# A change to a kernel

A Trainium2 kernel in raw Bass. Each change is traced through the code before it is run; then its result is given, and at the end why.

## The inputs

From the reference program:

~~~python
kernel_name = 'mk_decoder_preln_d2_seqx_r8_73dbb5'
~~~

The reference program's inputs, by name, type and shape:

~~~text
x: float32 [16, 56, 256]
ctx_2048: float32 [16, 1500, 256]
mask_BxSx4224_bf0: bool [16, 56, 528]
L0_attn_W_qkv: float32 [8192, 256]
L0_attn_W_z: float32 [4096, 256]
L0_attn_W_b: float32 [32, 256]
L0_attn_W_a: float32 [32, 256]
L0_attn_conv_w: float32 [8192, 4]
L0_attn_dt_bias: float32 [32]
L0_attn_A_log: float32 [32]
L0_attn_norm_w: float32 [128]
L0_attn_W_out: float32 [256, 4096]
L0_xattn_wq: float32 [256, 256]
L0_xattn_wk: float32 [256, 256]
L0_xattn_wv: float32 [256, 256]
L0_xattn_wo: float32 [256, 256]
L0_ffn_gate_w: float32 [8, 256]
L0_ffn_w1: float32 [8, 512, 256]
L0_ffn_w2: float32 [8, 256, 512]
L0_ffn_w3: float32 [8, 512, 256]
L1_attn_Wq: float32 [256, 256]
L1_attn_bq: float32 [256]
L1_attn_Wk: float32 [128, 256]
L1_attn_bk: float32 [128]
L1_attn_Wv: float32 [128, 256]
L1_attn_bv: float32 [128]
L1_attn_Wo: float32 [256, 256]
L1_attn_bo: float32 [256]
L1_attn_rand_matrix: float32 [8, 16]
L1_xattn_Wq: float32 [256, 2048]
L1_xattn_Wk: float32 [256, 512]
L1_xattn_Wv: float32 [256, 512]
L1_xattn_Wo: float32 [2048, 256]
L1_xattn_q_norm_w: float32 [128]
L1_xattn_k_norm_w: float32 [128]
L1_ffn_W_r: float32 [8, 256]
L1_ffn_b_r: float32 [8]
L1_ffn_W1: float32 [1024, 256]
L1_ffn_b1: float32 [1024]
L1_ffn_W2: float32 [256, 1024]
L1_ffn_b2: float32 [256]
L1_ffn_A1: float32 [8, 8, 256]
L1_ffn_B1: float32 [8, 1024, 8]
L1_ffn_A2: float32 [8, 8, 1024]
L1_ffn_B2: float32 [8, 256, 8]
~~~

## The kernel

This version passes the check below. Parts that the changes do not touch are left out, as marked.

~~~python
from collections import namedtuple
from contextlib import ExitStack
import numpy as np
import concourse.bass as bass
from concourse import mybir
F32 = mybir.dt.float32
F32R = mybir.dt.float32r
ALU = mybir.AluOpType
ACT = mybir.ActivationFunctionType
AX = mybir.AxisListType
BATCH, SEQ, HID = 16, 56, 256
PAIRS = BATCH // 2
PT = 2 * SEQ
TOK = BATCH * SEQ
HALF = TOK // 2
HPAIRS = PAIRS // 2
CC = HID // 128
BANK = 512
SPLIT_TERMS = ((0, 0), (0, 1), (1, 0))
NK, DK, NV, KC = 16, 128, 32, 4
VPK = NV // NK
GROUPS = 4
GK = NK // GROUPS
GV = GK * VPK
SYS = PAIRS * GV
UNITS = PAIRS * GV // 4
BLK = SEQ // 2
CTX, KT = 1500, 125
NKT = CTX // KT
KS = 500
NKS = CTX // KS
E0, F0 = 8, 512
ECUTS = TOK // 128
ETILES, WSLOTS, EROW = 2 * ECUTS + E0 - 1, 4, HID + 1
E1, R1, F1 = 8, 8, 1024
LSCALE = 2.0
AH, AHKV, AD = 16, 8, 16
AF = AD // 2
QKH = AH + AHKV
# ... lines 40 to 48 stand in the diff
def sem(nc, ctx, name):
    handle = nc.alloc_semaphore(name)
    ctx.callback(nc.clear_and_free_semaphores, [handle])
    return handle
def sems(nc, ctx, tag, names, pairs="", slots=""):
    ctx.callback(nc.all_engine_barrier)
    found = [sem(nc, ctx, f"{tag}_{n}") for n in names.split()]
    found += [[sem(nc, ctx, f"{tag}_{n}{j}") for j in range(2)] for n in pairs.split()]
    found += [[sem(nc, ctx, f"{tag}_{n}{j}") for j in range(ContextValues.SLOTS)] for n in slots.split()]
    return namedtuple("Semaphores", f"{names} {pairs} {slots}")(*found)
def load_constants(nc, k, t):
    with ExitStack() as ctx:
        s = sems(nc, ctx, "init", "loaded filled")
        block = ctx.enter_context(nc.Block())
        @block.sync
        def _(sp):
            sp.dma_start(k.x[:], t["x"].rearrange("(p q) d -> q p d", q=PT)).then_inc(s.loaded, 16)
            sp.dma_start(k.ident[:], t["ident"]).then_inc(s.loaded, 16)
            sp.wait_ge(s.loaded, 32)
        @block.gpsimd
        def _(pool):
            nc.gpsimd.memset(k.ones[:], 1.0).then_inc(s.filled, 1)
            nc.gpsimd.memset(k.minus_half[:], -0.5).then_inc(s.filled, 1)
            nc.gpsimd.memset(k.half[:], 0.5).then_inc(s.filled, 1)
            nc.gpsimd.memset(k.eps6[:], 1e-6).then_inc(s.filled, 1)
            pool.wait_ge(s.filled, 4)
def store_result(nc, k, out):
    with ExitStack() as ctx:
        s = sems(nc, ctx, "end", "stored")
        block = ctx.enter_context(nc.Block())
        @block.sync
        def _(sp):
            sp.dma_start(out.rearrange("(p q) d -> q p d", q=PT), k.x[:]).then_inc(s.stored, 16)
            sp.wait_ge(s.stored, 16)
def layernorm(nc, k, tag, loads, early=(), keep=None):
    with ExitStack() as ctx:
        stats = sb(nc, ctx, f"{tag}_stats", [PT, PAIRS, 6])
        meanvar = sb(nc, ctx, f"{tag}_meanvar", [PT, PAIRS, 2])
        vareps = sb(nc, ctx, f"{tag}_vareps", [PT, PAIRS])
        rstd = sb(nc, ctx, f"{tag}_rstd", [PT, PAIRS])
        xn = keep if keep is not None else sb(nc, ctx, f"{tag}_xn", [PT, PAIRS, HID])
        ps = pb(nc, ctx, f"{tag}_ps", 4)
        s = sems(nc, ctx, tag, "loaded stats meanvar var_ready rstd_ready xn_ready turned copied")
        block = ctx.enter_context(nc.Block())
        @block.sync
        def _(sp):
            for dst, src in loads:
                sp.dma_start(dst, src).then_inc(s.loaded, 16)
            for dst, src, landed in early:
                sp.dma_start(dst, src).then_inc(landed, 16)
            sp.wait_ge(s.loaded, 16 * len(loads))
        @block.vector
        def _(dve):
            for p in range(PAIRS):
                nc.vector.bn_stats(stats[:, p, :], k.x[:, p, :]).then_inc(s.stats, 1)
            for p in range(PAIRS):
                dve.wait_ge(s.stats, p + 1)
                nc.vector.bn_aggr(meanvar[:, p, :], stats[:, p, :]).then_inc(s.meanvar, 1)
            dve.wait_ge(s.meanvar, PAIRS)
            nc.vector.tensor_scalar_add(vareps[:], meanvar[:, :, 1], 1e-5).then_inc(s.var_ready, 1)
            dve.wait_ge(s.rstd_ready, 1)
            for p in range(PAIRS):
                nc.vector.tensor_scalar(xn[:, p, :], k.x[:, p, :], meanvar[:, p, 0:1], rstd[:, p:p + 1],
                                        ALU.subtract, ALU.mult).then_inc(s.xn_ready, 1)
            for b in (1, 3):
                dve.wait_ge(s.turned, b + 1)
                nc.vector.tensor_copy(k.xnT[:, b % CC, (b // CC) * HALF:(b // CC + 1) * HALF],
                                      ps[:, b, 0:HALF]).then_inc(s.copied, 1)
        @block.gpsimd
        def _(pool):
            pool.wait_ge(s.var_ready, 1)
            nc.gpsimd.tensor_tensor(rstd[:], vareps[:], k.minus_half[0:PT, 0:PAIRS], ALU.pow)\
                .then_inc(s.rstd_ready, 1)
        @block.tensor
        def _(pe):
            for b in range(4):
                pe.wait_ge(s.xn_ready, HPAIRS * (b // CC + 1))
                for p in range(HPAIRS):
                    last = nc.tensor.transpose(ps[:, b, p * PT:(p + 1) * PT],
# ... lines 128 to 131 left out
        def _(act):
            for b in (0, 2):
                act.wait_ge(s.turned, b + 1)
                nc.scalar.copy(k.xnT[:, b % CC, (b // CC) * HALF:(b // CC + 1) * HALF],
# ... lines 136 to 139 left out
def gdn_gates(nc, k, t, gdn):
    with ExitStack() as ctx:
# ... lines 142 to 155 left out
        ps = pb(nc, ctx, "gg_ps", 1)
# ... lines 157 to 160 left out
        def _(pe):
            for p in range(PAIRS):
                for c in range(CC):
                    last = nc.tensor.matmul(psv[:, p, :], k.xnT[:, c, p * PT:(p + 1) * PT], wba[:, c, :],
# ... lines 165 to 197 left out
def gdn_project(nc, k, t, grp, s, ctx):
# ... lines 199 to 206 left out
    proj = pb(nc, ctx, "gp_proj", 4)
    psk = pb(nc, ctx, "gp_psk", 2)
    psv = pb(nc, ctx, "gp_psv", 2)
# ... lines 210 to 223 left out
    def _(pe):
        def project(h, n, q):
# ... lines 226 to 228 left out
            for c in range(CC):
                last = nc.tensor.matmul(proj[:, q % 4, 0:HALF], wt[h % 2][:, q // 2, c, :],
                                        k.xnT[:, c, (q % 2) * HALF:(q % 2 + 1) * HALF],
# ... lines 232 to 293 left out
    def _(dve):
        def convolve(h, n, tile):
            dve.wait_ge(s.evac, 8 * n + 2 * tile + 2)
            dst = conv[:, h % 2, tile, :].rearrange("c (b t) -> c b t", t=SEQ)
            for tap in range(KC - 1):
                if tap:
                    dve.wait_ge(s.conv_step, STEPS * n + 2 * tile + tap)
                done = s.conv_done if tap == KC - 2 else s.conv_step
# ... lines 302 to 304 left out
        def norms(h, n):
            dve.wait_ge(s.ssq, n + 1)
            dve.wait_ge(s.roots, 2 * n)
# ... lines 308 to 310 left out
            nc.vector.reciprocal(k.rnk2[:, h, :], nsq[:, 0, :]).then_inc(s.rnk2, 1)
# ... lines 312 to 317 left out
                                        k.kqmask[:].unsqueeze(1).broadcast_to([PT, 2, 2 * PT]),
                                        ALU.mult).then_inc(s.gm_done, 1)
        def values(h, n, tiles):
            dve.wait_ge(s.roots, 2 * n + 2)
            for q in tiles:
                dve.wait_ge(s.v_turned[h % 2], 4 * (grp * 2 + h // 2) + q + 1)
                nc.vector.tensor_tensor(k.v[:, h * VPK + q // 2, (q % 2) * HPAIRS:(q % 2 + 1) * HPAIRS, :],
                                        psv[0:PT, q % 2, :].rearrange("q (p d) -> q p d", p=HPAIRS),
                                        nk[:, (q % 2) * HPAIRS:(q % 2 + 1) * HPAIRS].unsqueeze(2)
                                        .broadcast_to([PT, HPAIRS, 128]), ALU.mult).then_inc(s.v_done, 1)
        nc.vector.memset(raw[:, :, :, 0:KC - 1], 0.0).then_inc(s.padded, 1)
        dve.wait_ge(s.padded, grp + 1)
        for new, old, n in heads():
            for part in range(4):
                if old is not None:
                    if part == 0:
                        norms(old, n - 1)
                    if part < 2:
                        mask(old, n - 1, (2 * part, 2 * part + 1))
                    else:
                        values(old, n - 1, (2 * part - 4, 2 * part - 3))
                if new is not None:
                    convolve(new, n, part)
    @block.gpsimd
    def _(pool):
        for new, old, n in heads():
            if old is not None:
                pool.wait_ge(s.nsq_ready, n)
                pool.wait_ge(s.v_done, 4 * (n - 1))
                nc.gpsimd.tensor_tensor(nk[:], nsq[:, 0, :], k.half[0:PT, 0:PAIRS], ALU.pow).then_inc(s.roots, 1)
                nc.gpsimd.tensor_tensor(k.rnq[:, old, :], nsq[:, 1, :], k.minus_half[0:PT, 0:PAIRS],
                                        ALU.pow).then_inc(s.roots, 1)
            if new is not None:
                pool.wait_ge(s.ssq, n)
                for which in range(2):
                    pool.wait_ge(s.conv_done, 4 * n + which + 1)
                    nc.gpsimd.tensor_tensor(sq[:, which, :], conv[:, new % 2, which, :], conv[:, new % 2, which, :],
                                            ALU.mult).then_inc(s.squared, 1)
class ContextValues:
    SLOTS = 3
    def __init__(self, nc, k, t, s, ctx, tag, ps, first, tiles_before):
        self.nc, self.k, self.t, self.s, self.ps = nc, k, t, s, ps
        self.first, self.first_piece, self.before = *first, tiles_before
        self.w = sb(nc, ctx, f"{tag}_wv", [128, CC, XKV * XD])
        self.raw = sb(nc, ctx, f"{tag}_vraw", [128, self.SLOTS, CC, 256])
        self.stage = sb(nc, ctx, f"{tag}_vstage", [128, 2, XKV * XD])
    def load_weights(self, sp):
        sp.dma_start(self.w[:], self.t["x_wv"]).then_inc(self.s.v_w, 16)
    def load(self, act, y):
        if y >= self.SLOTS:
            act.wait_ge(self.s.v_ps, self.before + 2 * (y - self.SLOTS + 1))
        act.dma_start(self.raw[:, y % self.SLOTS], self.t["c_pieces"][self.first_piece + y]).then_inc(self.s.v_raw[y % self.SLOTS], 16)
    def product(self, pe, x, uses_before):
        y = x // 2
        slot = y % self.SLOTS
        if x % 2 == 0:
            pe.wait_ge(self.s.v_raw[slot], uses_before * 16 + 16 * (y // self.SLOTS + 1))
        if x >= 2:
            pe.wait_ge(self.s.v_staged, self.before + x - 1)
        for c in range(CC):
            last = self.nc.tensor.matmul(self.ps[:, x % 2, :], self.raw[:, slot, c, x % 2 * KT:x % 2 * KT + 128],
                                         self.w[:, c, :], start=(c == 0), stop=(c == CC - 1))
        last.then_inc(self.s.v_ps, 1)
    def evict(self, act, x, tiles):
        act.wait_ge(self.s.v_ps, self.before + x + 1)
        if x >= 2:
            act.wait_ge(self.s.v_out[x % 2], self.before * 8 + 16 * (x // 2))
        self.nc.scalar.copy(self.stage[:, x % 2, :], self.ps[:, x % 2, :]).then_inc(self.s.v_staged, 1)
        act.wait_ge(self.s.v_staged, self.before + x + 1)
        act.dma_start(self.k.values_hbm[self.first + x], self.stage[:, x % 2, :])\
            .then_inc(self.s.v_out[x % 2], 16)
        if x % 2 and x // 2 + self.SLOTS < tiles // 2:
            self.load(act, x // 2 + self.SLOTS)
    def finish(self, eng, tiles):
        for j in range(2):
            eng.wait_ge(self.s.v_out[j], self.before * 8 + 8 * tiles)
def gdn_systems_and_solve(nc, k, t, grp, s, ctx):
    cs = sb(nc, ctx, "gs_cs", [PT, PAIRS, GV])
    wz = k.shared[:, 0:CC * 512].rearrange("c (k n) -> c k n", k=CC)
# ... lines 397 to 411 stand in the diff
        return grp * UNITS + u + 1
    def return_systems(eng, half):
        eng.wait_ge(s.t_out[half], 16 * (grp + 1))
        eng.wait_ge(s.zeroed, grp + 1)
        for b in range(2):
            r0 = half * SEQ + b * BLK
            eng.dma_start(k.tt[r0:r0 + BLK, :, r0:r0 + BLK],
                          k.scratch_t[half, b].rearrange("m r c -> r m c")).then_inc(s.t_in, 16)
    @block.sync
    def _(sp):
        made.load_weights(sp)
        sp.dma_start(wz, t["gdn_wz"][grp][:, :, 0:512]).then_inc(s.wz_in, 16)
        CHUNK = PAIRS // 4
        for part in range(4):
            for j in range(2):
                sp.wait_ge(s.apt[j], 4 * PAIRS * grp + 4 * CHUNK * (part + 1))
            m = slice(part * CHUNK * GV, (part + 1) * CHUNK * GV)
            for half in range(2):
                for b in range(2):
                    r0 = half * SEQ + b * BLK
                    sp.dma_start(k.scratch_a[half, b, m].rearrange("m r c -> r m c"),
                                 k.apt[r0:r0 + BLK, 0, m, r0:r0 + BLK]).then_inc(s.a_out, 16)
        sp.wait_ge(s.a_out, 256 * (grp + 1))
        for half in range(2):
            sp.dma_start(flat(asys[half * SYS:(half + 1) * SYS]),
                         k.scratch_a[half].rearrange("b m r c -> m b (r c)")).then_inc(s.a_in, 16)
        sp.wait_ge(s.z, upto(PAIRS - 1))
        sp.dma_start(wz, t["gdn_wz"][grp][:, :, 512:1024]).then_inc(s.wz_in, 16)
        sp.wait_ge(s.solved, (BLK - 1) * (grp + 1))
        for half in range(2):
            sp.dma_start(k.scratch_t[half].rearrange("b m r c -> m b (r c)"),
                         flat(tsys[half * SYS:(half + 1) * SYS])).then_inc(s.t_out[half], 16)
        return_systems(sp, 0)
    @block.gpsimd
    def _(pool):
        with pool.Fori(0, PAIRS) as p:
            for j in range(2):
                pool.wait_ge(s.emm[j], grp * PAIRS + p)
                nc.gpsimd.tensor_tensor(urhs[:, j], k.upto[:].unsqueeze(1).broadcast_to([PT, 4, PT]),
                                        k.logdecay[:, p, bass.ds(grp * GV + j * 4, 4)].unsqueeze(2)
                                        .broadcast_to([PT, 4, PT]), ALU.mult).then_inc(s.u_ready[j], 1)
        nc.gpsimd.memset(tsys[:], 0.0).then_inc(s.t_zero, 1)
        pool.wait_ge(s.t_zero, 2 * grp + 1)
        for j in range(2):
            pool.wait_ge(s.apt[j], 4 * PAIRS * (grp + 1))
        ones = k.ones[0:2 * SYS, 0:2 * BLK].rearrange("m (b r) -> m b r", b=2)
        nc.gpsimd.tensor_tensor(flat(tsys[:])[:, :, 0:BLK * BLK:BLK + 1], ones, ones, ALU.mult).then_inc(s.t_zero, 1)
        nc.gpsimd.memset(k.gmtt[:], 0.0).then_inc(s.zeroed, 1)
        made.finish(pool, TILES)
        pool.wait_ge(s.t_in, 64 * (grp + 1))
    @block.tensor
    def _(pe):
        for p in range(PAIRS):
            for j in range(2):
                pe.wait_ge(s.u_ready[j], grp * PAIRS + p + 1)
                pe.wait_ge(s.dec_ready[j], grp * PAIRS + p)
                nc.tensor.matmul(ps_e[0:PT, j, 0:4 * PT], k.after[:], urhs[:, j], start=True, stop=True)\
                    .then_inc(s.emm[j], 1)
            if p == 0:
                pe.wait_ge(s.v_w, 16 * grp + 16)
            made.product(pe, p, grp * (TILES // 2 // made.SLOTS))
        for q in range(2):
# ... lines 474 to 483 stand in the diff
                made.product(pe, x, grp * (TILES // 2 // made.SLOTS))
    @block.scalar
    def _(act):
        for y in range(made.SLOTS):
            made.load(act, y)
        for p in range(PAIRS):
            for j in range(2):
                act.wait_ge(s.emm[j], grp * PAIRS + p + 1)
                act.wait_ge(s.apt[j], 4 * (grp * PAIRS + p))
                nc.scalar.activation(dec[j][:, :, 1:], ps_e[0:PT, j, 0:4 * PT].rearrange("q (v w) -> q v w", v=4),
                                     ACT.Exp).then_inc(s.dec_ready[j], 1)
            made.evict(act, p, TILES)
        for q in range(2):
# ... lines 497 to 503 stand in the diff
    @block.vector
    def _(dve):
        nc.vector.memset(dec[0][:, :, 0:1], 1.0).then_inc(s.lead, 1)
        nc.vector.memset(dec[1][:, :, 0:1], 1.0).then_inc(s.lead, 1)
        nc.vector.tensor_tensor(cs[:].rearrange("q p (h e) -> q p h e", e=VPK),
                                k.beta[:, :, bass.ds(grp * GV, GV)].rearrange("q p (h e) -> q p h e", e=VPK),
                                k.rnk2[:].rearrange("q h p -> q p h").unsqueeze(3)
                                .broadcast_to([PT, PAIRS, GK, VPK]), ALU.mult).then_inc(s.lead, 1)
        with dve.Fori(0, PAIRS) as p:
            for j in range(2):
                dve.wait_ge(s.lead, 3 * grp + 3)
                dve.wait_ge(s.dec_ready[j], grp * PAIRS + p + 1)
                for v in range(4):
                    vh = j * 4 + v
                    nc.vector.scalar_tensor_tensor(
                        out=k.apt[:, :, bass.ds(p * GV + vh, 1), :].rearrange("q a m w -> q a (m w)"),
                        in0=overlap_view(dec[j], v, 2, PT), scalar=cs[:, p, vh:vh + 1],
# ... lines 521 to 535 stand in the diff
                .then_inc(s.solved, 1)
def gdn_output(nc, k, t, grp, s, ctx):
    rq = sb(nc, ctx, "go_rq", [PT, PAIRS, GV])
    rq2 = sb(nc, ctx, "go_rq2", [PT, PAIRS, GV])
    y = sb(nc, ctx, "go_y", [PT, 3, 512])
    d = sb(nc, ctx, "go_d", [PT, 2, 512])
    r = sb(nc, ctx, "go_r", [PT, 512])
    w = sb(nc, ctx, "go_w", [PT, 512])
    osq = sb(nc, ctx, "go_osq", [PT, 512])
    ssq = sb(nc, ctx, "go_ssq", [PT, 4])
    mean = sb(nc, ctx, "go_mean", [PT, 4])
    eps = sb(nc, ctx, "go_eps", [PT, 4])
    root = sb(nc, ctx, "go_root", [PT, 4])
    fac = sb(nc, ctx, "go_fac", [PT, 4])
    og = sb(nc, ctx, "go_og", [PT, 512])
    ogn = sb(nc, ctx, "go_ogn", [PT, 512])
    ogT = sb(nc, ctx, "go_ogT", [128, 2, 4 * PT])
    wo = sb(nc, ctx, "go_wo", [128, GV, HID])
    ps = pb(nc, ctx, "go_ps", 8)
    Y, R, W, O, T, OUT = (0, 1), (2, 3), 4, 5, 6, 7
    block = ctx.enter_context(nc.Block())
    def unit(u):
        return u // 2, u % 2, (u // 2) * GV + (u % 2) * 4
    def upto(u):
        return grp * UNITS + u + 1
    def quad(x):
        return x.rearrange("q (v n) -> q v n", v=4)
    @block.sync
    def _(sp):
        sp.dma_start(wo[:], t["gdn_wo"][grp]).then_inc(s.wo_in, 16)
        sp.dma_start(k.shared[:], t["gdn_w"][(grp + 1) * GK]).then_inc(s.w_in[0], 16)
    @block.tensor
    def _(pe):
        for i in range(UNITS + 6):
            u = i
            if u < UNITS:
                p, q, m = unit(u)
                if u >= 2:
                    pe.wait_ge(s.y_ready, upto(u - 2))
                    pe.wait_ge(s.d_ready, upto(u - 2))
                for v in range(4):
                    last = nc.tensor.matmul(ps[0:PT, Y[u % 2], v * 128:(v + 1) * 128], k.tt[:, m + v, :],
                                            k.v[:, q * 4 + v, p, :], start=True, stop=True)
                last.then_inc(s.y, 1)
            u = i - 1
            if 0 <= u < UNITS:
                p, q, m = unit(u)
                pe.wait_ge(s.y_ready, upto(u))
                if u >= 2:
                    pe.wait_ge(s.r_ready, upto(u - 2))
                for v in range(4):
                    last = nc.tensor.matmul(ps[0:PT, R[u % 2], v * 128:(v + 1) * 128], k.apt[:, 0, m + v, :],
                                            y[:, u % 3, v * 128:(v + 1) * 128], start=True, stop=True)
                last.then_inc(s.r, 1)
            u = i - 2
            if 0 <= u < UNITS:
                p, q, m = unit(u)
                pe.wait_ge(s.r_ready, upto(u))
                pe.wait_ge(s.w_ready, upto(u - 1))
                for v in range(4):
                    last = nc.tensor.matmul(ps[0:PT, W, v * 128:(v + 1) * 128], k.tt[:, m + v, :],
                                            r[:, v * 128:(v + 1) * 128], start=True, stop=True)
                last.then_inc(s.w, 1)
            u = i - 3
            if 0 <= u < UNITS:
                p, q, m = unit(u)
                pe.wait_ge(s.w_ready, upto(u))
                pe.wait_ge(s.og, upto(u - 1))
                pe.wait_ge(s.osq, upto(u - 1))
                for v in range(4):
                    last = nc.tensor.matmul(ps[0:PT, O, v * 128:(v + 1) * 128], k.apt[:, 1, m + v, :],
                                            w[:, v * 128:(v + 1) * 128], start=True, stop=True)
                last.then_inc(s.o, 1)
            u = i - 5
            if 0 <= u < UNITS:
                pe.wait_ge(s.ogn, upto(u))
                pe.wait_ge(s.ogT, upto(u - 1))
                for v in range(4):
                    last = nc.tensor.transpose(ps[:, T, v * PT:(v + 1) * PT], ogn[:, v * 128:(v + 1) * 128],
# ... lines 615 to 643 left out
            if u == 0:
                act.wait_ge(s.wo_in, 16 * grp + 16)
                nc.scalar.mul(wo[:], wo[:], k.normw[:]).then_inc(s.wo_scaled, 1)
            u = i - 5
            if 0 <= u < UNITS:
                act.wait_ge(s.turned, upto(u))
                if u >= 2:
                    act.wait_ge(s.out, upto(u - 2))
                nc.scalar.copy(ogT[:, u % 2, :], ps[:, T, 0:4 * PT]).then_inc(s.ogT, 1)
    @block.vector
    def _(dve):
        nc.vector.tensor_copy(rq[:].rearrange("q p (h e) -> q p h e", e=VPK),
                              k.rnq[:].rearrange("q h p -> q p h").unsqueeze(3)
                              .broadcast_to([PT, PAIRS, GK, VPK])).then_inc(s.rq, 1)
        dve.wait_ge(s.rq, 2 * grp + 1)
        nc.vector.scalar_tensor_tensor(out=rq2[:], in0=rq[:], scalar=1.0 / 128, in1=rq[:],
                                       op0=ALU.mult, op1=ALU.mult).then_inc(s.rq, 1)
        for i in range(UNITS + 6):
            u = i
            if u < UNITS:
                p, q, m = unit(u)
                dve.wait_ge(s.y_ready, upto(u))
                if u >= 2:
                    dve.wait_ge(s.r_ready, upto(u - 2))
                nc.vector.tensor_tensor(quad(d[:, u % 2, :]), k.v[:, q * 4:q * 4 + 4, p, :], quad(ps[0:PT, Y[u % 2], :]),
                                        ALU.subtract).then_inc(s.d_ready, 1)
            u = i - 1
            if 0 <= u < UNITS:
                dve.wait_ge(s.r, upto(u))
                dve.wait_ge(s.d_ready, upto(u))
                dve.wait_ge(s.w, upto(u - 1))
                nc.vector.tensor_tensor(r[:], ps[0:PT, R[u % 2], :], d[:, u % 2, :], ALU.add).then_inc(s.r_ready, 1)
            u = i - 2
            if 0 <= u < UNITS:
                dve.wait_ge(s.w, upto(u))
                dve.wait_ge(s.o, upto(u - 1))
                nc.vector.tensor_tensor(w[:], ps[0:PT, W, :], y[:, u % 3, :], ALU.add).then_inc(s.w_ready, 1)
            u = i - 3
            if 0 <= u < UNITS:
                dve.wait_ge(s.osq, upto(u))
                dve.wait_ge(s.mean, upto(u - 1))
                nc.vector.tensor_reduce(ssq[:], quad(osq[:]), AX.X, ALU.add).then_inc(s.ssq_o, 1)
                dve.wait_ge(s.ogn, upto(u - 1))
                nc.vector.tensor_tensor(og[:], ps[0:PT, O, :], k.gate[:, u, :], ALU.mult).then_inc(s.og, 1)
            u = i - 6
            if 0 <= u < UNITS and u % 2:
                p = u // 2
                dve.wait_ge(s.out, upto(u))
                nc.vector.tensor_tensor(k.x[:, p, :], k.x[:, p, :], ps[0:PT, OUT, 0:HID], ALU.add)\
                    .then_inc(s.added, 1)
    @block.gpsimd
    def _(pool):
        pool.wait_ge(s.rq, 2 * grp + 2)
        for i in range(UNITS + 6):
            u = i - 3
            if 0 <= u < UNITS:
                p, q, m = unit(u)
                pool.wait_ge(s.ssq_o, upto(u))
                nc.gpsimd.tensor_tensor(mean[:], ssq[:], rq2[:, p, q * 4:q * 4 + 4], ALU.mult).then_inc(s.mean, 1)
                pool.wait_ge(s.mean, upto(u))
                nc.gpsimd.tensor_tensor(eps[:], mean[:], k.eps6[0:PT, 0:4], ALU.add).then_inc(s.eps, 1)
                pool.wait_ge(s.eps, upto(u))
                nc.gpsimd.tensor_tensor(root[:], eps[:], k.minus_half[0:PT, 0:4], ALU.pow).then_inc(s.root, 1)
                pool.wait_ge(s.root, upto(u))
                nc.gpsimd.tensor_tensor(fac[:], root[:], rq[:, p, q * 4:q * 4 + 4], ALU.mult).then_inc(s.fac, 1)
                pool.wait_ge(s.fac, upto(u))
                pool.wait_ge(s.og, upto(u))
                pool.wait_ge(s.turned, upto(u - 1))
                nc.gpsimd.tensor_tensor(quad(ogn[:]), quad(og[:]), fac[:].unsqueeze(2).broadcast_to([PT, 4, 128]),
                                        ALU.mult).then_inc(s.ogn, 1)
        pool.wait_ge(s.w_in[0], 32 * grp + 48)
def gated_delta_rule(nc, k, t):
    with ExitStack() as ctx:
        k.beta = sb(nc, ctx, "beta", [PT, PAIRS, NV])
        k.logdecay = sb(nc, ctx, "logdecay", [PT, PAIRS, NV])
        k.after = sb(nc, ctx, "after", [PT, PT])
        k.upto = sb(nc, ctx, "upto", [PT, PT])
        k.kqmask = sb(nc, ctx, "kqmask", [PT, 2 * PT])
# ... lines 722 to 728 stand in the diff
        k.v = sb(nc, ctx, "values", [PT, GV, PAIRS, 128])
        k.gmtt = sb(nc, ctx, "gmtt", [PT, GK * PAIRS * 2 * PT])
        k.tt = k.gmtt[:].rearrange("q (m w) -> q m w", w=PT)
        k.apt = sb(nc, ctx, "apt", [PT, 2, SYS, PT])
        k.rnk2 = sb(nc, ctx, "rnk2", [PT, GK, PAIRS])
        k.rnq = sb(nc, ctx, "rnq", [PT, GK, PAIRS])
        k.scratch_a = nc.dram_tensor("scratch_a", [2, 2, SYS, BLK, BLK], F32, kind="Internal").ap()
        k.scratch_t = nc.dram_tensor("scratch_t", [2, 2, SYS, BLK, BLK], F32, kind="Internal").ap()
        with nc.Fori(0, GROUPS) as grp:
            with ExitStack() as inner:
                gdn_project(nc, k, t, grp, s, inner)
            with ExitStack() as both:
                k.gate = sb(nc, both, "gates", [PT, UNITS, 512])
                for part in (gdn_systems_and_solve, gdn_output):
                    with ExitStack() as inner:
                        part(nc, k, t, grp, s, inner)
def context_loads(k, t, p):
    for e in range(2):
        yield k.kvT[:, p % 2, e], t["c_ctxT"][2 * p + e][:, :, 0:CTX], k.ca.t_in[p % 2]
    for e in range(2):
        yield k.kv[:, p % 2, e], t["c_ctx"][2 * p + e], k.ca.n_in[p % 2]
def context_projections(nc, k, t):
    with ExitStack() as ctx:
        wq = sb(nc, ctx, "cp_wq", [128, CC, HID])
        wk = sb(nc, ctx, "cp_wk", [128, CC, HID])
        wv = sb(nc, ctx, "cp_wv", [128, CC, HID])
        layernorm(nc, k, "ln1", [(wq[:], t["c_wq"]), (wk[:], t["c_wk"]), (wv[:], t["c_wv"]), (k.wo[:], t["c_wo"])],
                  early=[load for p in range(2) for load in context_loads(k, t, p)])
        ps = pb(nc, ctx, "cp_ps", 8)
        s = sems(nc, ctx, "cp", "product even odd padded")
        block = ctx.enter_context(nc.Block())
        @block.gpsimd
        def _(pool):
            nc.gpsimd.memset(k.qP[:, :, :, SEQ:], 0.0).then_inc(s.padded, 1)
            pool.wait_ge(s.padded, 1)
        @block.tensor
        def _(pe):
            for n in range(16):
                if n >= 8:
                    pe.wait_ge((s.even, s.odd)[n % 2], (n - 8) // 2 + 1)
                if n < 8:
                    w, f, half = (wq, wk)[n // 4], n // 2 % 2, n % 2
                    for c in range(CC):
                        last = nc.tensor.matmul(ps[:, n, 0:HALF], w[:, c, f * 128:(f + 1) * 128],
                                                k.xnT[:, c, half * HALF:(half + 1) * HALF],
                                                start=(c == 0), stop=(c == CC - 1))
                else:
                    for e in range(2):
                        b = 2 * (n - 8) + e
                        for c in range(CC):
                            last = nc.tensor.matmul(ps[0:SEQ, n % 8, e * HID:(e + 1) * HID],
                                                    k.xnT[:, c, b * SEQ:(b + 1) * SEQ], wv[:, c, :],
                                                    start=(c == 0), stop=(c == CC - 1))
                last.then_inc(s.product, 1)
        def evacuate(eng, n, copy, scaled):
            eng.wait_ge(s.product, n + 1)
            done = (s.even, s.odd)[n % 2]
            if n < 4:
                f, half = n // 2, n % 2
                scaled(k.qP[:, f, half * PAIRS:(half + 1) * PAIRS, 0:SEQ],
                       ps[:, n, 0:HALF].rearrange("d (b n) -> d b n", n=SEQ), 1 / 16).then_inc(done, 1)
            elif n < 8:
                copy(k.knT[:, n // 2 % 2, n % 2 * HALF:(n % 2 + 1) * HALF], ps[:, n, 0:HALF]).then_inc(done, 1)
            else:
                copy(k.vnew[:, 2 * (n - 8):2 * (n - 8) + 2, :].rearrange("q b d -> q (b d)"),
                     ps[0:SEQ, n % 8, :]).then_inc(done, 1)
        @block.scalar
        def _(act):
            for n in range(0, 16, 2):
                evacuate(act, n, nc.scalar.copy, nc.scalar.mul)
        @block.vector
        def _(dve):
            for n in range(1, 16, 2):
                evacuate(dve, n, nc.vector.tensor_copy, nc.vector.tensor_scalar_mul)
def context_softmax(nc, k, t):
    KEYS = CTX + SEQ
    SPAN = KEYS // 4
    NT = NKT + 1
    QT = 4
    LATER = PAIRS - 2
    with ExitStack() as ctx:
# ... lines 810 to 816 left out
        ps_s = pb(nc, ctx, "cs_ps_s", 4)
        ps_t = pb(nc, ctx, "cs_ps_t", 2)
        ps_o = pb(nc, ctx, "cs_ps_o", 1)
        ps_x = pb(nc, ctx, "cs_ps_x", 1)
# ... lines 821 to 836 left out
        def _(pe):
            def scores(p, spans):
                if 0 in spans:
                    pe.wait_ge(k.ca.t_in[p % 2], 32 * (p // 2) + 32)
# ... lines 841 to 953 left out
def add_projection(nc, k, tag, w, srcT, chunks, bias=None):
    with ExitStack() as ctx:
        ps = pb(nc, ctx, f"{tag}_ps", 8)
# ... lines 957 to 975 left out
def context_attention(nc, k, t):
    with ExitStack() as ctx:
# ... lines 978 to 983 left out
        k.ca = sems(nc, ctx, "ca", "", pairs="t_in n_in")
        context_projections(nc, k, t)
        context_softmax(nc, k, t)
def route(nc, k, tag, norm_tag, weight, bias, experts=8, loads=(), awaited=None,
          pool_work=None, act_work=None, keep=None):
    N = PAIRS * experts
    with ExitStack() as ctx:
        w = sb(nc, ctx, f"{tag}_w", [128, CC, experts])
        earlier = sb(nc, ctx, f"{tag}_earlier", [PT, experts * experts])
# ... lines 993 to 1002 left out
        before = sb(nc, ctx, f"{tag}_before", [PT, N, experts])
        operands = [(w[:], weight), (earlier[:], k.t["earlier"])]
        if bias is not None:
            operands.append((brow[:], bias))
        layernorm(nc, k, norm_tag, operands, keep=keep)
        ps = pb(nc, ctx, f"{tag}_ps", 1)
# ... lines 1009 to 1022 left out
        def _(pe):
            for p in range(PAIRS):
                for c in range(CC):
                    last = nc.tensor.matmul(ps[0:PT, 0, p * experts:(p + 1) * experts],
                                            k.xnT[:, c, p * PT:(p + 1) * PT], w[:, c, :],
# ... lines 1028 to 1073 left out
def routed_experts(nc, k, t, s, plan):
# ... lines 1075 to 1077 left out
    FT = F0 // 128
    W13 = CC * F0
    with ExitStack() as ctx:
# ... lines 1081 to 1084 left out
        before = sb(nc, ctx, "es_before", [128, E0, E0])
# ... lines 1086 to 1099 left out
        gate = sb(nc, ctx, "et_gate", [128, 2, FT * 128])
# ... lines 1101 to 1104 left out
        up = pb(nc, ctx, "et_up", 4)
        pt = pb(nc, ctx, "et_pt", 2)
        down = pb(nc, ctx, "et_down", 2)
# ... lines 1108 to 1186 left out
        def _(act):
# ... lines 1188 to 1191 left out
            for n in range(ETILES + 1):
                i = n
                if i < ETILES:
# ... lines 1195 to 1197 left out
                    nc.scalar.activation(gate[:, i % 2, :], up[:, i % 2 * 2, :], ACT.Silu).then_inc(s.gated, 1)
# ... lines 1199 to 1208 left out
        def _(dve):
# ... lines 1210 to 1262 left out
            for n in range(ETILES + 1):
# ... lines 1264 to 1272 left out
                if 0 <= i < ETILES:
# ... lines 1274 to 1277 left out
                    nc.vector.tensor_tensor(flat(hid[:, i % 2]), gate[:, i % 2, :], up[:, i % 2 * 2 + 1, :],
# ... lines 1279 to 1314 left out
def routed_swiglu(nc, k, t):
    with ExitStack() as ctx:
# ... lines 1317 to 1322 left out
        plan = sb(nc, ctx, "rs_plan", [128, t["s_plan"].shape[1]])
# ... lines 1324 to 1330 left out
        ids = plan[0:PT, t["s_plan"].shape[1] - 2 * PAIRS:].rearrange("q (m p) -> q m p", m=2)
# ... lines 1332 to 1340 left out
def feature_products(nc, k, t):
# ... lines 1342 to 1347 left out
    with ExitStack() as ctx:
# ... lines 1349 to 1368 left out
        ps = pb(nc, ctx, "fp_ps", 8)
# ... lines 1370 to 1380 left out
        def _(pe):
            for p in range(PAIRS):
                for c in range(CC):
                    last = nc.tensor.matmul(ps[0:PT, p, :], k.xnT[:, c, p * PT:(p + 1) * PT], w[:, c, :],
# ... lines 1385 to 1427 left out
        def _(dve):
# ... lines 1429 to 1455 left out
            for p in range(PAIRS):
                dve.wait_ge(s.feat, p + 1)
                prod = ps[0:PT, 4 + p % 4, 0:QKH * AF].rearrange("q (h f) -> q h f", f=AF)
                at = arg[:, p * QKH:(p + 1) * QKH, :]
                nc.vector.tensor_copy(at[:, :, 0:AF], prod).then_inc(s.argued, 1)
                nc.vector.tensor_scalar_add(at[:, :, AF:], prod, float(np.pi / 2)).then_inc(s.argued, 1)
# ... lines 1462 to 1469 left out
def feature_mix(nc, k, t):
    QN, KN = AH * AD, AHKV * AD
    with ExitStack() as ctx:
        prod = sb(nc, ctx, "fm_prod", [PT, 2, AH, AHKV, AD])
# ... lines 1474 to 1477 left out
        ps = pb(nc, ctx, "fm_ps", 4)
        ps_v = pb(nc, ctx, "fm_psv", 2)
# ... lines 1480 to 1482 left out
        s = sems(nc, ctx, "fm", "prod scored prod2 mixed out back turned copied")
        block = ctx.enter_context(nc.Block())
        @block.gpsimd
        def _(pool):
            for p in range(PAIRS):
# ... lines 1488 to 1490 left out
                nc.gpsimd.tensor_tensor(prod[:, p % 2], feat[:, 0:AH, :].unsqueeze(2)
                                        .broadcast_to([PT, AH, AHKV, AD]),
                                        feat[:, AH:, :].unsqueeze(1).broadcast_to([PT, AH, AHKV, AD]),
                                        ALU.mult).then_inc(s.prod, 1)
        @block.vector
        def _(dve):
            for p in range(PAIRS):
                dve.wait_ge(s.prod, p + 1)
                nc.vector.tensor_reduce(score[:, p % 2], prod[:, p % 2], AX.X, ALU.add).then_inc(s.scored, 1)
# ... lines 1500 to 1559 left out
def grouped_queries(nc, k, t, pre):
    QUADS = PAIRS * XKV
    with ExitStack() as ctx:
# ... lines 1563 to 1573 left out
        ps = pb(nc, ctx, "gq_ps", 4)
        pt = pb(nc, ctx, "gq_pt", 2)
# ... lines 1576 to 1591 left out
        def _(pe):
            for u in range(QUADS + 2):
                if u < QUADS:
# ... lines 1595 to 1597 left out
                    for c in range(CC):
                        last = nc.tensor.matmul(ps[0:PT, u % 4, :], k.xnT[:, c, p * PT:(p + 1) * PT],
# ... lines 1600 to 1664 left out
def grouped_softmax(nc, k, t, pre):
# ... lines 1666 to 1672 left out
    with ExitStack() as ctx:
# ... lines 1674 to 1691 left out
        ps_s = pb(nc, ctx, "gx_ps_s", 3)
        ps_t = pb(nc, ctx, "gx_ps_t", 2)
        ps_k = pb(nc, ctx, "gx_ps_k", 2)
        ps_o = pb(nc, ctx, "gx_ps_o", 1)
# ... lines 1696 to 1703 left out
        def plan(first, last):
            tasks, n = [], 0
            def turn(kind, e, x):
                nonlocal n
                tasks.append((kind, e, x, n % 2, n // 2))
# ... lines 1709 to 1713 left out
            for e in range(2 * HP):
# ... lines 1715 to 1720 left out
                tasks.append(("scores", e, 0, None, None))
# ... lines 1722 to 1724 left out
                tasks.append(("exp", e, 0, None, None))
                for tile in made:
                    tasks.append(("scale_keys", e, tile, None, None))
                for tile in made:
                    if tile % QT == QT - 1 and not (last and tile // QT > 0):
                        tasks.append(("split", e, tile // QT, None, None))
                if e % 2 and (e > 1 or not first):
                    tasks.append(("late_values", e - 3, 0, 0, copies))
                if old:
                    turn("turn_probs", e - 1, ROUNDS - 1)
                tasks.append(("norm", e, 0, None, None))
                if h % 2 and not (last and j == 1 and h == HP - 1):
                    tasks.append(("low_keys", e, (h // 2 + 1) % XKV, None, None))
                if h == 0 and not (last and j == 1):
                    tasks.append(("halve_queries", e, 0, None, None))
                if e % 2 == 0 and old:
                    tasks.append(("early_values", e - 2, 0, (n - 1) % 2, so_far()))
                for x in range(max(len(made), len(tiles))):
                    if x < len(tiles):
                        tasks.append(("make_keys", e, tiles[x], None, None))
                        tasks.append(("square_keys", e, tiles[x], None, None))
                    if x < len(made):
                        turn("turn_keys", e, made[x])
                for tile in tiles:
                    tasks.append(("sum_keys", e, tile, None, None))
                if h % 2 == 0 and not (last and j == 1 and h == HP - 2):
                    tasks.append(("high_keys", e, (h // 2 + 1) % XKV, None, so_far()))
                if e == 1 and not first:
                    tasks.append(("project", -1, 0, None, None))
# ... lines 1754 to 2039 left out
def lora_slots(nc, k, a1):
    ER = E1 * R1
    with ExitStack() as ctx:
        chosen = sb(nc, ctx, "ls_chosen", [PT, 2, PAIRS, E1])
        z = sb(nc, ctx, "ls_z", [PT, 2, PAIRS, 128])
        ps = pb(nc, ctx, "ls_ps", 1)
        pt = pb(nc, ctx, "ls_pt", 4)
        s = sems(nc, ctx, "ls", "product onehot chosen weight scaled zeroed masked turned copied low summed")
# ... lines 2048 to 2050 left out
        def _(pool):
            nc.gpsimd.memset(z[:], 0.0).then_inc(s.zeroed, 1)
        @block.tensor
        def _(pe):
            for p in range(PAIRS):
                for c in range(CC):
                    last = nc.tensor.matmul(psv[:, p, :], k.xnT[:, c, p * PT:(p + 1) * PT], a1[:, c, :],
# ... lines 2058 to 2073 left out
        def _(dve):
# ... lines 2075 to 2084 left out
            dve.wait_ge(s.zeroed, 1)
# ... lines 2086 to 2099 left out
def lora_mlp(nc, k, w1s, b1xs, b1, w2a2, b2x, b2):
    FT = F1 // 128
    ER = E1 * R1
    with ExitStack() as ctx:
# ... lines 2104 to 2107 left out
        up = pb(nc, ctx, "lm_up", 4)
        down = pb(nc, ctx, "lm_down", 2)
        pt = pb(nc, ctx, "lm_pt", 2)
        s = sems(nc, ctx, "lm", "upped differed based changed first_gelued gelued downed weighed parted zeroed summed turned copied last added")
# ... lines 2112 to 2114 left out
        both = sb(nc, ctx, "lm_both", [128, 2, HALF])
        @block.gpsimd
        def _(pool):
            nc.gpsimd.memset(z2[:], 0.0).then_inc(s.zeroed, 1)
# ... lines 2119 to 2177 left out
        def _(dve):
# ... lines 2179 to 2192 left out
            dve.wait_ge(s.zeroed, 1)
# ... lines 2194 to 2214 left out
def routed_lora(nc, k, t):
    with ExitStack() as ctx:
# ... lines 2217 to 2225 left out
        ER, FT = E1 * R1, F1 // 128
# ... lines 2227 to 2238 left out
        to_split = ((k.xs, k.xnT), (w1s, w1), (b1xs, b1x))
# ... lines 2240 to 2254 left out
def decoder(nc, t, out, stages=range(6)):
    with ExitStack() as ctx:
        k = Shared()
        k.x = sb(nc, ctx, "x", [PT, PAIRS, HID])
        k.xnT = sb(nc, ctx, "xnT", [128, CC, TOK])
# ... lines 2260 to 2271 left out
def lay_out(**inputs):
    a = {n: np.asarray(v) for n, v in inputs.items()}
    f = np.ascontiguousarray
    def chunked(w):
        return f(w.T.reshape(-1, 128, w.shape[0]).transpose(1, 0, 2))
# ... lines 2277 to 2283 left out
    for h in range(NK):
# ... lines 2285 to 2287 left out
        per_head.append(np.concatenate([mats.reshape(128, -1), taps.reshape(128, -1)], axis=1))
# ... lines 2289 to 2315 left out
    after = np.zeros((128, 128))
# ... lines 2317 to 2356 left out
def kernel(**inputs):
    import concourse.bacc as _bacc
    from concourse.bass_utils import run_bass_kernel_spmd as _run
    arrays = lay_out(**inputs)
    nc = _bacc.Bacc("TRN2", target_bir_lowering=False, num_devices=1)
    t = {n: nc.dram_tensor(n, v.shape, mybir.dt.from_np(v.dtype), kind="ExternalInput").ap()
# ... lines 2363 to 2367 left out
~~~

## The check

Each version is built for the chip and then run in the instruction-level simulator with its race detector on. The run must end, and the outputs must be finite and agree with the reference within bounds. A version can fail by a data race, a semaphore race, a deadlock, NaN or inf, wrong values, a read of memory that it has not written, or a refusal by the build. The simulator fills memory that was never written with NaN and refuses most reads of bytes that still belong to an earlier tile.

## Change 1, to the kernel above

~~~diff
--- before.py
+++ after.py
@@ -40,9 +40,20 @@
 XH, XKV, XD = 16, 4, 128
 XG = XH // XKV
 SOLVE_TILES, ROUTED_TILES, PRODUCT_TILES = 30, (10, 6), 12
+_use=0
+_peak=[]
+def _drop(b):
+    global _use
+    _use-=b
 class Shared:
     pass
 def sb(nc, ctx, name, shape, dt=F32):
+    import numpy as _n
+    global _use,_peak
+    b=int(_n.prod(shape[1:]))*4
+    _use+=b
+    ctx.callback(_drop,b)
+    _peak.append((_use,name))
     return ctx.enter_context(nc.sbuf_tensor(f"{name}_sb", list(shape), dt))
 def pb(nc, ctx, name, banks):
     return ctx.enter_context(nc.psum_tensor(name, [128, banks, BANK], F32))
@@ -397,15 +408,15 @@
     asys = sb(nc, ctx, "gv_asys", [2 * SYS, 2, BLK, BLK])
     tsys = sb(nc, ctx, "gv_tsys", [2 * SYS, 2, BLK, BLK])
     prod = sb(nc, ctx, "gv_prod", [2 * SYS, 2, BLK, BLK])
-    ps_e = pb(nc, ctx, "gs_ps", 2)
-    ps = pb(nc, ctx, "gv_ps", 4)
+    ps_e = pb(nc, ctx, "gs_ps", 4)
+    aturn = ps_e[:].rearrange("q k n -> q (k n)")[:, 0:2 * BLK * BLK].rearrange("q (b c j) -> q b c j", b=2, c=BLK)
+    ps = pb(nc, ctx, "gv_ps", 2)
     ps_v = pb(nc, ctx, "gv_psv", 2)
     made = ContextValues(nc, k, t, s, ctx, "gv", ps_v, (grp * SOLVE_TILES, grp * (SOLVE_TILES // 2)), grp * SOLVE_TILES)
     block = ctx.enter_context(nc.Block())
     flat = lambda x: x.rearrange("m b r c -> m b (r c)")
     urhs = asys[0:PT].rearrange("q b r c -> q (b r c)")[:, 0:8 * PT].rearrange("q (j v w) -> q j v w", j=2, v=4)
-    dec = [prod[0:PT].rearrange("q b r c -> q (b r c)")[:, j * 4 * (PT + 1):(j + 1) * 4 * (PT + 1)]
-           .rearrange("q (v w) -> q v w", v=4) for j in range(2)]
+    dec = [ps_e[0:PT, 2 + j, 0:4 * (PT + 1)].rearrange("q (v w) -> q v w", v=4) for j in range(2)]
     TILES = SOLVE_TILES
     FILLS = range(PAIRS, 2 * PAIRS), range(2 * PAIRS, TILES)
     def upto(u):
@@ -474,10 +485,10 @@
             pe.wait_ge(s.wz_in, 32 * grp + 16 * (q + 1))
             for p in range(PAIRS):
                 u = q * PAIRS + p
-                if u >= 4:
-                    pe.wait_ge(s.silu, upto(u - 4))
+                if u >= 2:
+                    pe.wait_ge(s.silu, upto(u - 2))
                 for c in range(CC):
-                    last = nc.tensor.matmul(ps[0:PT, u % 4, :], k.xnT[:, c, p * PT:(p + 1) * PT], wz[:, c, :],
+                    last = nc.tensor.matmul(ps[0:PT, u % 2, :], k.xnT[:, c, p * PT:(p + 1) * PT], wz[:, c, :],
                                             start=(c == 0), stop=(c == CC - 1))
                 last.then_inc(s.z, 1)
             for x in FILLS[q]:
@@ -497,7 +508,7 @@
             for p in range(PAIRS):
                 u = q * PAIRS + p
                 act.wait_ge(s.z, upto(u))
-                nc.scalar.activation(k.gate[:, 2 * p + q, :], ps[0:PT, u % 4, :], ACT.Silu).then_inc(s.silu, 1)
+                nc.scalar.activation(k.gate[:, 2 * p + q, :], ps[0:PT, u % 2, :], ACT.Silu).then_inc(s.silu, 1)
             for x in FILLS[q]:
                 made.evict(act, x, TILES)
         return_systems(act, 1)
@@ -521,15 +532,17 @@
                         in1=k.gmtt[:, bass.ds((vh // VPK) * PAIRS * 2 * PT + p * 2 * PT, 2 * PT)]
                         .rearrange("q (a w) -> q a w", a=2),
                         op0=ALU.mult, op1=ALU.mult).then_inc(s.apt[j], 1)
-        dve.wait_ge(s.a_in, 32 * (grp + 1))
-        dve.wait_ge(s.t_zero, 2 * grp + 2)
         for j in range(2):
             dve.wait_ge(s.apt[j], 4 * PAIRS * (grp + 1))
+        dve.wait_ge(s.a_in, 32 * (grp + 1))
+        nc.vector.tensor_copy(aturn, asys[:].rearrange("m b j c -> m b c j")).then_inc(s.a_turned, 1)
+        dve.wait_ge(s.t_zero, 2 * grp + 2)
+        dve.wait_ge(s.a_turned, grp + 1)
         for c in range(1, BLK):
             if c > 1:
                 dve.wait_ge(s.solved, (BLK - 1) * grp + c - 1)
             nc.vector.tensor_tensor(prod[:, :, 0:c, 0:c], tsys[:, :, 0:c, 0:c],
-                                    asys[:, :, 0:c, c].unsqueeze(2).broadcast_to([2 * SYS, 2, c, c]),
+                                    aturn[:, :, c, 0:c].unsqueeze(2).broadcast_to([2 * SYS, 2, c, c]),
                                     ALU.mult).then_inc(s.prod, 1)
             dve.wait_ge(s.prod, (BLK - 1) * grp + c)
             nc.vector.tensor_reduce(tsys[:, :, 0:c, c], prod[:, :, 0:c, 0:c], AX.X, ALU.add)\
@@ -722,7 +735,7 @@
         k.normw = sb(nc, ctx, "normw", [128, 1])
         k.shared = sb(nc, ctx, "shared", [128, 4 * CC * 128 + 4 * KC])
         s = sems(nc, ctx, "gdn", "evac projected squared v_done ssq gm_done kq_done conv_done nsq_ready "
-                 "conv_step padded roots rnk2 lead a_out a_in solved t_in t_zero zeroed prod "
+                 "conv_step padded roots rnk2 lead a_out a_in a_turned solved t_in t_zero zeroed prod "
                  "wz_in wo_in v_w v_ps v_staged silu z y_ready d_ready y r r_ready w w_ready o og osq ogn ogT turned out added "
                  "wo_scaled ssq_o mean eps root fac rq", pairs="w_in v_turned emm u_ready dec_ready apt v_out t_out", slots="v_raw")
         gdn_gates(nc, k, t, s)
~~~

### Trace

1. The diff, hunk by hunk.
   - `sb` gains a Python counter: `_use`, `_peak`, and a `_drop` callback.
   - `ps_e` grows from 2 to 4 banks and `ps` shrinks from 4 to 2. `aturn` is a view of `ps_e`, and `dec` moves from SBUF `prod` to `ps_e` banks 2 and 3.
   - On PE, `u % 4` becomes `u % 2` and the `silu` wait uses `u - 2`.
   - On ACT, the silu reads `ps` bank `u % 2`.
   - On DVE, the `apt` waits move ahead of `a_in`. A `tensor_copy` fills `aturn` and increments `a_turned`, and the solve reads `aturn` instead of `asys`.
   - The semaphore list gains `a_turned`.

2. Counter hunk. `_use`, `_peak` and `_drop` run while the program is built and emit no instruction. `_drop` is defined before `sb` and receives `b` by value. The hunk changes no address.

3. PSUM space. Before the change the section held 2 + 4 + 2 banks; now it holds 4 + 2 + 2 = 8. The other kernel sections open their own stacks. Eight banks of 2 KiB fit exactly.

4. Shape of `aturn`. `2 * BLK * BLK` = 2·28·28 = 1568 of the 4·512 = 2048 floats, so it covers banks 0 to 2 and 32 floats of bank 3. `SYS` = 8·8 = 64, so `asys` has 128 partitions, as has `ps_e`. The copy gives `aturn[m,b,c,j] = asys[m,b,j,c]`. The solve reads `aturn[:, :, c, 0:c]`, which equals the old `asys[:, :, 0:c, c]` for c = 1, 14 and 27. The product has one PSUM input (`aturn`) and one SBUF input (`tsys`), which respects the one-PSUM-input limit the Trainium skill states for VectorE. The fp32 write into PSUM is also legal.

5. Shape of `dec`. `4 * (PT + 1)` = 4·113 = 452 floats, inside a 512-float bank. ACT writes columns 1 to 112 of each v, and DVE memsets column 0. In the `scalar_tensor_tensor`, `in0` is now PSUM while `in1` is `k.gmtt` and the scalar is `cs`, both in SBUF. One tensor input from PSUM is legal. The body of `overlap_view` is left out; its operand still has unit element steps.

6. `ps` with two banks. For u = 0 and 1 there is no wait. For u = 2, PE waits `silu >= upto(0)` = grp·16 + 1, the completed read of bank 0. For u = 15 it waits `upto(13)`, the read of bank 1. ACT waits `z >= upto(u)` and reads the same `u % 2`. ACT issues the silus in order and PE never runs further ahead than two, so each bank alternates. For q = 1, u = 8 waits on the silu of u = 6, which ACT reaches before the `FILLS[0]` evictions. No cycle forms.

7. `a_turned`. One increment per group, wait `grp + 1`: group 0 waits for 1 and group 3 for 4. The copy waits `a_in >= 32*(grp+1)`, two DMAs of 16 per group. SP issues those after `a_out`, which follows `apt`, so the earlier `apt` wait on DVE delays nothing that feeds it. `t_zero` is still awaited before `tsys` is read.

8. Does `aturn` overwrite live `ps_e` data? It covers the `emm` outputs in banks 0 and 1, and `dec` in banks 2 and 3. DVE waits `apt[j] >= 32*(grp+1)` for both j. Every `apt` increment follows `dec_ready`, hence ACT's read of bank j, hence the matmul. All uses of the four banks are complete before the copy, and later PE work in this part goes to `ps` and `ps_v`. This closes at the `apt` wait.

9. Do `dec` reads and rewrites in the loop collide in banks 2 and 3? For p = 1, ACT waits `apt[j] >= 4*(grp*8 + 1)`, which is all four DVE reads of p = 0; p = 7 waits for 28 within group 0. DVE waits `dec_ready[j] >= grp*8 + p + 1`. The two engines alternate on bank 2 + j. PE writes only banks 0 and 1 there. The steady loop closes.

10. What of the first trip? DVE begins with `nc.vector.memset(dec[0][:, :, 0:1], 1.0).then_inc(s.lead, 1)` and the same for `dec[1]`. These now write banks 2 and 3. ACT's first write is `nc.scalar.activation(dec[j][:, :, 1:], ...)` into the same bank and the same partitions. In SBUF the columns were disjoint and needed no order. The Trainium skill's PSUM page says two engines on one bank and quadrant collide even at disjoint columns, and asks for a guard by bank.

11. Is there a path from the memset to that activation? For p = 0, ACT waits `emm[j] >= grp*8 + 1` and `apt[j] >= 32*grp`. In group 0 the second is 0; in later groups it is met by the previous group. `emm[j]` comes from PE, which waits `u_ready[j]` and `dec_ready[j] >= grp*8`. `u_ready` comes from Pool, whose first trip waits `emm[j] >= grp*8` and reads `k.upto` and `k.logdecay`. None of these waits on `s.lead`, which only DVE awaits, before its `scalar_tensor_tensor`. The three first `made.load` calls on ACT have y below `SLOTS` and wait for nothing. Nothing therefore orders the memset before or after the activation.

12. How close are they in time? The memset is the first DVE instruction after the block starts. The activation follows a Pool product of 448 columns and a matmul. On a likely timeline the memset of four floats per partition has finished by then. A check that needs real overlap would not see it; one that asks for ordering would. Elsewhere the kernel does order same-bank reads: the `d` subtraction in `gdn_output` waits `y_ready`, although it reads bank `Y` and `k.v` rather than `y`.

13. Weighing. Shapes, legality, counts and the solve's new operand all close. The remaining fault is the unordered pair on banks 2 and 3, present in each group on every schedule as a missing order, though unlikely to overlap in time. The forecast is a PSUM bank conflict between the DVE memset of `dec` and ACT's first `Exp`, with some doubt over whether the detector flags accesses far apart in time.

Verdict before the run: it fails with a data race (chance of passing: 36 in 100).

### Result

The version failed with a data race.

~~~text
PsumBankConflict: PSUM bank conflict (core 0): Activation WRITE(gs_ps) and the earlier DVE WRITE(gs_ps) both use PSUM bank 2, partitions 0-31, and nothing orders them: the earlier instruction is DVE instruction #123 and engine Activation is only synchronized with DVE instructions through #122.
Prior Instruction I-2593 : DVE Memset out=[dt.float32@gs_ps_set+1024:[[2048, 112], [113, 4]]] mode=Const constant=1065353216  update:S[gdn_lead]++1
Current Instruction I-1987 : ACT Activation wait:S[gdn_apt0]>=R[Activation_tmp_1984] out=[dt.float32@gs_ps_set+1025:[[2048, 112], [113, 4], [1, 112]]] in=[dt.float32@gs_ps_set:[[2048, 112], [1, 448]], 0, 1, 0] func=ActivationFunctionType.Exp  update:S[gdn_dec_ready0]++1
~~~

## Trying a fix

Steps 10 and 11 found it: the prior write is DVE memset #123 of dec[0] column 0 in bank 2, the current one ACT's first Exp, which waits on gdn_apt0 and is synchronized only through #122. ACT needs a wait on s.lead, covering bank 3 too.

~~~diff
--- before.py
+++ after.py
@@ -498,4 +498,5 @@
         for y in range(made.SLOTS):
             made.load(act, y)
+        act.wait_ge(s.lead, 3 * grp + 3)
         for p in range(PAIRS):
             for j in range(2):
~~~

Each group adds two memset increments and one from the cs product, so 3 * grp + 3 covers both banks. None of those three instructions waits for ACT, so no cycle forms. Later writes to banks 2 and 3 already follow apt, and the aturn copy follows every dec read. The remaining risk is a hidden fault in the left-out overlap_view or the PSUM operands; a pass is likely. Chance of passing: 86 in 100.

The patched version passed the check.

The run confirms that a wait on `s.lead` before the first `Exp` supplies the missing order for both banks; the patched version was not run on a chip. It cures the fault with more order than needed: `3 * grp + 2` covers both memsets, and the third increment follows them on DVE. What it gives up is a possible overlap of the `cs` product with the first `Exp`. The change itself stays whole.

## Why change 1 failed

The rule is an order per PSUM bank and quadrant between two engines, even where their columns are disjoint; it comes from the Trainium skill's PSUM page, and the detector applies it. Before the change `dec` lay in the SBUF tensor `prod`, where the memset of column 0 and the `Exp` into columns 1 to 112 shared no bytes and needed no wait.

On a chip the page reports an error and bad data when the accesses overlap in time. The memset probably ends long before the matmul, so an actual collision is not shown; not run.

The trace in hindsight. Steps 10 and 11 decided it, and both hold. Step 12's doubt, whether a check "that needs real overlap would not see it", is settled: the detector asks for an order, however far apart the accesses are. Its remark that the `d` subtraction orders same-bank reads rests on left-out ACT lines of `gdn_output`. Step 5's statement that the operand has unit element steps rests on the left-out body of `overlap_view`; the patched version still uses it on PSUM `dec` and passes. The lines of steps 6 to 9, on the `ps` ring, `a_turned`, the `aturn` copy and the `dec` loop, stand in the patched version unchanged.

To carry over. When a buffer moves from SBUF to PSUM, recheck every pair of accesses by two engines that had no order between them, such as writes to disjoint columns, reads against reads and first-trip initialising memsets: in PSUM the order is needed per bank and quadrant.
